# A Hyena layer, context attention and a quantized feed-forward, with residuals

A Trainium2 kernel in raw Bass, and a series of changes to it. Each change is traced through the code, then its result is given.

The kernel runs three stages one after another: `hyena` writes its normalized rows to `x1_dram`, `attention` adds its result in `x2` in SBUF, and `feed_forward` works on `x2` with weights quantized to -1, 0 and 1. Each stage gives every engine one instruction stream, and explicit semaphores order the streams. In `feed_forward` the 32 tiles of 128 tokens pass through a software pipeline: in step `i` vector forms the hidden values of tile `i` in `hid`, scalar scales and rounds tile `i - 1` in place, tensor transposes tile `i - 2` from `hid` and runs the down projection of tile `i - 3`. Rounding adds `MAGIC`, so the integer stands in the low half of each float, and `low_halves` hands only that half to the transpose. Buffers such as `hid`, `silu` and `hq_t` have slots chosen by the tile number, and waits on counts such as `ht_mm` and `h_ready` guard their reuse.

## The inputs

The reference program's inputs, by name, type and shape:

~~~text
x: float32 [4, 1024, 256]
ctx_1024: float32 [4, 64, 256]
L0_attn_w_in: float32 [768, 256]
L0_attn_b_in: float32 [768]
L0_attn_conv_w: float32 [768, 3]
L0_attn_conv_b: float32 [768]
L0_attn_w1: float32 [64, 33]
L0_attn_b1: float32 [64]
L0_attn_w2: float32 [512, 64]
L0_attn_b2: float32 [512]
L0_attn_filt_bias: float32 [2, 256]
L0_attn_filt_decay: float32 [2, 256]
L0_attn_w_out: float32 [256, 256]
L0_attn_b_out: float32 [256]
L0_xattn_W_q: float32 [256, 256]
L0_xattn_b_q: float32 [256]
L0_xattn_W_k: float32 [256, 256]
L0_xattn_b_k: float32 [256]
L0_xattn_W_v: float32 [256, 256]
L0_xattn_b_v: float32 [256]
L0_xattn_W_out: float32 [256, 256]
L0_xattn_b_out: float32 [256]
L0_ffn_w_gate: float32 [1024, 256]
L0_ffn_w_up: float32 [1024, 256]
L0_ffn_w_down: float32 [256, 1024]
~~~

## The kernel

This version passes the check below. Parts that the changes do not touch are left out, as marked.

~~~python
from contextlib import ExitStack
import numpy as np
import concourse.bass as bass
from concourse import mybir
F32 = mybir.dt.float32
BF16 = mybir.dt.bfloat16
I16 = mybir.dt.int16
ALU = mybir.AluOpType
ACT = mybir.ActivationFunctionType
AX_X = mybir.AxisListType.X
B, L, D = 4, 1024, 256
NTOK = B * L
NCTX = 64
HEADS, DH = 16, 16
INNER = 1024
ORDER = 2
EMB = 33
HID = 64
P = 128
DT = D // P
LN_EPS = 1e-5
FREQ = 10.0
N = 2 * L
Q = L // 4
MT = Q // P
ROOT_HALF = float(np.float32(np.sqrt(0.5)))
BANKS = 8
J_RES0, J_RES4 = 2, 3
COMPLEX_STEPS = {0: 2, 2: 1, 3: 5}
F_C0, F_SN0, F_S0, F_CN0, F_C4, F_S4 = 0, 2, 4, 6, 8, 10
F_COMPLEX = {2: 12, 1: 24, 5: 36}
F_BLOCKS = 48
I_COMPLEX = {2: 0, 1: 4 * 2 * Q, 5: 8 * 2 * Q}
I_RES0, I_RES4 = 12 * 2 * Q, 12 * 2 * Q + 2 * Q
I_COLS = 12 * 2 * Q + 4 * Q
MAGIC = 12582912.0
TWO_PI_HI = 6.28125
TWO_PI_MID = float(np.float32(2 * np.pi - 6.28125))
TWO_PI_LO = float(np.float32(2 * np.pi - 6.28125 - float(np.float32(2 * np.pi - 6.28125))))
PI_CLAMP = 3.1415925
G_OUT = 4
def shape_constants():
    m = np.arange(Q)
    def angle(g, k2):
        return 2 * np.pi * ((np.outer(m, g + 8 * k2)) % N) / N
    fwd = np.zeros((P, F_BLOCKS, P))
    def put(block, mat):
        for mt in range(MT):
            fwd[:, block + mt, :] = mat[mt * P:(mt + 1) * P]
# ... lines 50 to 91 left out
    def __init__(self, per_step, before=0):
        self.per_step, self.before, self.k, self.step = per_step, before, 0, 0
    def tick(self):
        self.k += 1
        return self.now()
    def now(self):
        return self.before + self.per_step * self.step + self.k
    def begin(self, step):
        self.step, self.k = step, 0
def hyena(nc, d, x1_dram):
    with ExitStack() as ctx:
        def sb(name, shape, dt=F32):
            return ctx.enter_context(nc.sbuf_tensor(name, shape, dt))
        def sem(name):
            return ctx.enter_context(nc.semaphore(name))
# ... lines 107 to 143 left out
        PS = [ctx.enter_context(nc.psum_tensor(f"bank{i}", [P, 512], F32)) for i in range(8)]
        FB, IB = PS[0:4], PS[4:8]
# ... lines 146 to 160 left out
        TILES = (4, 5, 0, 1, 2, 3)
        GROUPS = L // P // G_OUT
        def proj_bank(i):
            return (FB if i < 4 else IB)[i % 4]
        block = ctx.enter_context(nc.Block())
        @block.sync
        def _(sp):
# ... lines 168 to 178 left out
            def load_xt(b):
                sp.dma_start(xt_in[:], d["x_t"].rearrange("(t p) (b n) -> p t b n", p=P, n=L)[:, :, b, :])\
                    .then_inc(ld_xt, 16)
            def out_group(b, g):
                i = GROUPS * b + g
                rows = bass.ds(b * L + g * G_OUT * P, G_OUT * P)
                if not (isinstance(i, int) and i == 0):
                    sp.wait_ge(st_x1, 16 * i)
                sp.dma_start(x_tok[:], d["x"][rows, :].rearrange("(t p) n -> p t n", p=P)).then_inc(ld_xtok, 16)
                sp.wait_ge(x1_ready, i + 1)
                sp.dma_start(x1_dram[rows, :].rearrange("(t p) n -> p t n", p=P), x_tok[:]).then_inc(st_x1, 16)
            load_xt(0)
            sp.dma_start(inv_m[:], d["c_inv"]).then_inc(ld_inv, 16)
# ... lines 192 to 200 left out
            for g in range(GROUPS):
                out_group(B - 1, g)
            sp.wait_ge(st_x1, 16 * GROUPS * B)
        @block.tensor
        def _(pe):
# ... lines 206 to 297 left out
            for i in range(L // P):
                if i >= 4:
                    pe.wait_ge(h_used, i - 3)
                mm(FB[i % 4][:, :], hid[:, i * P:(i + 1) * P], w2, start=True, stop=True).then_inc(h_mm, 1)
            pe.wait_ge(ld_fwd, 16)
            for n in range(ORDER):
# ... lines 304 to 316 left out
            turn(v_t)
            pe.wait_ge(consts_set, 2)
            fwd(0)
            pe.wait_ge(ld_inv, 16)
            def batch(b, last_one, first):
                u = 2 * b
                inv(u, 0, first)
                inv(u, 1)
                if not last_one:
                    pe.wait_ge(ld_xt, 16 * (b + 2))
                    pe.wait_ge(prod_done, 8 * (u + 1))
                    if not first:
                        pe.wait_ge(out_used, 4 * b)
                    project(b + 1, 0, 4)
                    pe.wait_ge(res_evac, 12 * (b + 1) + 4)
                pe.wait_ge(gated, 2 * (u + 1))
                if last_one:
                    pe.wait_ge(prod_done, 8 * (u + 1))
                    pe.wait_ge(out_used, 4 * b)
                turn(x0_t)
                if not last_one:
                    pe.wait_ge(i_evac, 2 * (2 * u + 2))
                    pe.wait_ge(i2_free, 2 * u + 2)
                    project(b + 1, 4, 12)
                fwd(u + 1)
                if not last_one:
                    pe.wait_ge(res_evac, 12 * (b + 2))
                inv(u + 1, 0)
                if not last_one:
                    pe.wait_ge(conv_done, 6 * (b + 1) + 2)
                    pe.wait_ge(prod_done, 8 * (u + 2))
                    turn(v_t)
                inv(u + 1, 1)
                if not last_one:
                    fwd(u + 2)
                    pe.wait_ge(prod_done, 8 * (u + 3))
                pe.wait_ge(gated, 2 * (u + 2))
                out_project(b)
# ... lines 355 to 359 left out
        def _(act):
            fn = nc.scalar.activation
            seq = Ticks(0)
            act.wait_ge(ld_filter, 16 * 8)
            fn(decay_rate, decay_rate, ACT.Exp).then_inc(act_seq, 1)
            act.wait_ge(sin_arg, 1)
            fn(hid[0:HID, :], arg, ACT.Sin).then_inc(hid_ready, 1)
            act.wait_ge(act_seq, 1)
            for i in range(L // P):
                if i >= 2:
                    act.wait_ge(h_used, i - 1)
                fn(decay[:, i % 2, :], decay_rate, ACT.Exp, scale=neg_t[:, i:i + 1]).then_inc(decay_ready, 1)
            for n in range(ORDER):
                for q in range(4):
# ... lines 374 to 379 left out
            def evac_rows(b, t_from, t_to, first=False):
                for t in range(t_from, t_to):
# ... lines 382 to 390 left out
                    fn(dst, res[:, t % 2, 1:L + 1], ACT.Identity, bias=conv_b[:, TILES[t]:TILES[t] + 1],
                       scale=conv_w[:, TILES[t], 1:2]).then_inc(mid_tap, 1)
            def evac_turn(u):
                for a in range(2):
# ... lines 395 to 397 left out
            def evac_inverse(u, h, first=False):
# ... lines 399 to 401 left out
                act.wait_ge(inv_done, 4 * i + 2)
                fn(yq[:, 0:2, :], IB[I_0][:, :].rearrange("p (a m) -> p a m", a=2), ACT.Copy).then_inc(i_evac, 1)
                act.wait_ge(inv_done, 4 * i + 3)
                fn(yq[:, 2:4, :], IB[I_1][:, :].rearrange("p (a m) -> p a m", a=2), ACT.Copy).then_inc(i_evac, 1)
            act.wait_ge(ld_main, 16 * 7)
            act.wait_ge(consts_set, 2)
            act.wait_ge(z_ready, 4 * ORDER)
            evac_rows(0, 0, 6, first=True)
            evac_turn(0)
            def batch(b, last_one, first):
                u = 2 * b
                evac_inverse(u, 0, first)
                evac_inverse(u, 1)
                if not last_one:
                    if not first:
                        act.wait_ge(out_mm, 4 * b)
                    evac_rows(b + 1, 0, 2)
                act.wait_ge(z_ready, 4 * (u + ORDER) + 4)
                evac_turn(u + 1)
                if not last_one:
                    act.wait_ge(tr_done, 4 * (u + 2))
                    evac_rows(b + 1, 2, 6)
                evac_inverse(u + 1, 0)
                if not last_one:
                    act.wait_ge(z_ready, 4 * (u + 1 + ORDER) + 4)
                    evac_turn(u + 2)
                evac_inverse(u + 1, 1)
# ... lines 429 to 431 left out
            batch(B - 1, True, False)
        @block.gpsimd
        def _(pool):
            nc.gpsimd.memset(res[:], 0.0).then_inc(consts_set, 1)
            nc.gpsimd.memset(half_neg[:], -0.5).then_inc(consts_set, 1)
            def add_products(u, first=False):
                for j in range(BANKS):
                    pool.wait_ge(prod_done, 8 * u + j + 1)
                    if j == 0 and not first:
                        pool.wait_ge(inv_done, 8 * u)
                    s = 2 * (j % 2)
                    nc.gpsimd.tensor_tensor(spec_y[:, j, 0:D], prod[:, s, 0:D], prod[:, s + 1, D:2 * D], ALU.subtract)
                    nc.gpsimd.tensor_tensor(spec_y[:, j, D:2 * D], prod[:, s + 1, 0:D], prod[:, s, D:2 * D], ALU.add)\
                        .then_inc(y_ready, 1)
            def rstd_groups(b):
                for g in range(GROUPS):
                    pool.wait_ge(ld_xtok, 16 * (GROUPS * b + g + 1))
                    nc.gpsimd.tensor_tensor(x_tok[:], x_tok[:], b_out[:].unsqueeze(1).broadcast_to([P, G_OUT, D]),
                                            ALU.add).then_inc(biased, 1)
                    pool.wait_ge(var_ready, GROUPS * b + g + 1)
                    nc.gpsimd.tensor_tensor(rstd[:, :], rstd[:, :], half_neg[:, :], ALU.pow).then_inc(rstd_ready, 1)
            pool.wait_ge(z_ready, 4 * ORDER)
            pool.wait_ge(consts_set, 2)
            add_products(0, first=True)
            def batch(b, last_one):
                add_products(2 * b + 1)
                if not last_one:
                    add_products(2 * b + 2)
                rstd_groups(b)
            with pool.Fori(0, B - 1) as b:
                batch(b, False)
            batch(B - 1, True)
        @block.vector
        def _(dve):
            tt = nc.vector.tensor_tensor
            ts = nc.vector.tensor_scalar
            stt = nc.vector.scalar_tensor_tensor
            seq = Ticks(0)
            nc.vector.memset(hid[HID:HID + 1, :], 1.0).then_inc(hid_ready, 1)
            dve.wait_ge(ld_filter, 16 * 8)
            dve.wait_ge(hid_mm, 1)
# ... lines 473 to 481 left out
            for part in (TWO_PI_HI, TWO_PI_MID, TWO_PI_LO):
                stt(arg, turns, -part, arg, ALU.mult, ALU.add).then_inc(vec_seq, 1)
                dve.wait_ge(vec_seq, seq.tick())
            ts(arg, arg, PI_CLAMP, -PI_CLAMP, ALU.min, ALU.max).then_inc(sin_arg, 1)
            for i in range(L // P):
                dve.wait_ge(h_mm, i + 1)
# ... lines 488 to 493 left out
            def quarter_sums(x0, x1, x2, x3, s, n_seq):
# ... lines 495 to 501 left out
                dve.wait_ge(z_ready, 4 * s + 1)
                stt(z[:, ZA1], z[:, ZB2], ROOT_HALF, x0, ALU.mult, ALU.add).then_inc(vec_seq, 1); n_seq.tick()
                stt(z[:, ZB1], s13[:], ROOT_HALF, x2, ALU.mult, ALU.add).then_inc(z_ready, 1)
                stt(z[:, ZA5], z[:, ZB2], -ROOT_HALF, x0, ALU.mult, ALU.add).then_inc(vec_seq, 1); n_seq.tick()
                return stt(z[:, ZB5], s13[:], -ROOT_HALF, x2, ALU.mult, ALU.add).then_inc(z_ready, 1)
            for n in range(ORDER):
                if n:
                    dve.wait_ge(fwd_done, 4 * n)
                quarter_sums(*(h_time[:, 2 * a:2 * a + 2, n * D:(n + 1) * D] for a in range(4)), n, seq)
            def turned_sums(u):
                dve.wait_ge(fwd_done, 4 * (u + ORDER))
                dve.wait_ge(tr_done, 4 * u + 4)
                dve.wait_ge(xq_evac, 2 * u + 2)
                quarter_sums(xq[:, 0], xq[:, 1], FB[2][:, :].rearrange("p (m d) -> p m d", m=MT),
                             FB[3][:, :].rearrange("p (m d) -> p m d", m=MT), u + ORDER, seq)
            def products(u, n, first=False):
                for j in range(BANKS):
                    q = j // 2
                    if j % 2 == 0:
                        dve.wait_ge(fwd_done, 4 * (u + ORDER) + q + 1)
                    if not (first and j < 2):
                        dve.wait_ge(y_ready, 8 * u + j - 1)
                    s = 2 * (j % 2)
                    spectrum = FB[j % 4][:, :].rearrange("p (c d) -> p c d", c=2)
                    re = (spec_h0[:, n, :].rearrange("p (c d) -> p c d", c=2) if j == J_RES0
                          else spec_h[:, n, j, 0:D].unsqueeze(1).broadcast_to([P, 2, D]))
                    im = spec_h[:, n, j, D:2 * D].unsqueeze(1).broadcast_to([P, 2, D])
                    tt(prod[:, s, :].rearrange("p (c d) -> p c d", c=2), spectrum, re, ALU.mult)
                    tt(prod[:, s + 1, :].rearrange("p (c d) -> p c d", c=2), spectrum, im, ALU.mult)\
                        .then_inc(prod_done, 1)
            def quarters_out(u, h, gate, dst, turned=None):
# ... lines 533 to 551 left out
                dve.wait_ge(vec_seq, seq.now() - 2)
                stt(yq[:, 1, :], ef[:, 0, :], ROOT_HALF, prod[:, 3, Q:2 * Q], ALU.mult, ALU.add).then_inc(vec_seq, 1)
                seq.tick()
                stt(yq[:, 3, :], ef[:, 1, :], -ROOT_HALF, prod[:, 2, Q:2 * Q], ALU.mult, ALU.add).then_inc(vec_seq, 1)
                dve.wait_ge(vec_seq, seq.tick())
                if turned is not None:
                    dve.wait_ge(tr_done, turned)
                tt(dst, yq[:].rearrange("p a m -> p (a m)"), gate, ALU.mult).then_inc(gated, 1)
            def convolve(b, t_from, t_to):
                for t in range(t_from, t_to):
                    dst = (v_t[:, t, :] if t < 2 else x0_t[:, t - 2, :] if t < 4 else x1_t[:, b % 2, t - 4, :])
                    w = TILES[t]
                    dve.wait_ge(mid_tap, 6 * b + t + 1)
                    stt(dst, res[:, t % 2, 0:L], conv_w[:, w, 0:1], dst, ALU.mult, ALU.add).then_inc(vec_seq, 1)
                    dve.wait_ge(vec_seq, seq.tick())
                    stt(dst, res[:, t % 2, 2:L + 2], conv_w[:, w, 2:3], dst, ALU.mult, ALU.add).then_inc(conv_done, 1)
            def norm_out(b):
                for g in range(GROUPS):
                    i = GROUPS * b + g
                    dve.wait_ge(biased, i + 1)
                    for k in range(G_OUT // 2):
                        n = G_OUT // 2 * g + k
                        dve.wait_ge(out_mm, 4 * b + n + 1)
                        rows = x_tok[:, 2 * k:2 * k + 2, :]
                        tt(rows, FB[n][:, :].rearrange("p (t d) -> p t d", t=2), rows, ALU.add).then_inc(out_used, 1)
                        dve.wait_ge(out_used, 4 * b + n + 1)
                        for t in range(2 * k, 2 * k + 2):
                            nc.vector.bn_stats(stats[:, t, :], x_tok[:, t, :]).then_inc(vec_seq, 1); seq.tick()
                    dve.wait_ge(vec_seq, seq.now())
                    tt(mom[:, 0], stats[:, :, 1], stats[:, :, 4], ALU.add).then_inc(vec_seq, 1); seq.tick()
                    tt(mom[:, 1], stats[:, :, 1], stats[:, :, 4], ALU.subtract).then_inc(vec_seq, 1); seq.tick()
                    tt(mom[:, 2], stats[:, :, 2], stats[:, :, 5], ALU.add).then_inc(vec_seq, 1); seq.tick()
                    dve.wait_ge(vec_seq, seq.now())
                    ts(mean[:], mom[:, 0], 0.5, None, ALU.mult).then_inc(vec_seq, 1); seq.tick()
                    tt(mom[:, 1], mom[:, 1], mom[:, 1], ALU.mult).then_inc(vec_seq, 1); seq.tick()
                    ts(mom[:, 2], mom[:, 2], 1.0 / D, LN_EPS, ALU.mult, ALU.add).then_inc(vec_seq, 1); seq.tick()
                    dve.wait_ge(vec_seq, seq.now())
                    stt(rstd[:], mom[:, 1], 0.25, mom[:, 2], ALU.mult, ALU.add).then_inc(var_ready, 1)
                    dve.wait_ge(rstd_ready, i + 1)
                    for t in range(G_OUT):
                        last = ts(x_tok[:, t, :], x_tok[:, t, :], mean[:, t:t + 1], rstd[:, t:t + 1],
                                  ALU.subtract, ALU.mult)
                    last.then_inc(x1_ready, 1)
            dve.wait_ge(ld_main, 16 * 7)
            dve.wait_ge(consts_set, 2)
            convolve(0, 0, 6)
            turned_sums(0)
            products(0, 0, first=True)
            def batch(b, last_one):
                u = 2 * b
                gate1 = x1_t[:, b % 2, :, :]
                dve.wait_ge(conv_done, 6 * (b + 1))
                for h in range(2):
                    quarters_out(u, h, x0_t[:, h, :], x0_t[:, h, :])
                if not last_one:
                    convolve(b + 1, 0, 2)
                turned_sums(u + 1)
                if not last_one:
                    convolve(b + 1, 2, 6)
                products(u + 1, 1)
                quarters_out(u + 1, 0, gate1[:, 0, :], v_t[:, 0, :], None if last_one else 4 * (u + 3))
                if not last_one:
                    turned_sums(u + 2)
                quarters_out(u + 1, 1, gate1[:, 1, :], v_t[:, 1, :])
                if not last_one:
                    products(u + 2, 0)
                norm_out(b)
# ... lines 619 to 626 left out
PER_BATCH = 78
TILES_ALL = NTOK // P
CH = 4
CHUNKS = TILES_ALL // CH
CHUNKS_B = L // P // CH
HALF = INNER // 2
PAIRS = HEADS // 2
HEADS_T = P // DH
PV_W = 2 * DH + 2
FT = INNER // P
QMAX = 127.0
CLIP = 1e-5
def attention(nc, d, x1_dram, x2, w_gate, w_up, w_down, w_mean):
    with ExitStack() as ctx:
        def sb(name, shape, dt=F32):
            return ctx.enter_context(nc.sbuf_tensor(name, shape, dt))
        def sem(name):
            return ctx.enter_context(nc.semaphore(name))
        def psum(name, cols):
            return ctx.enter_context(nc.psum_tensor(name, [P, cols], F32))
        SET_UP = 3
# ... lines 648 to 716 left out
        def _(pe):
# ... lines 718 to 732 left out
            def turn_x(c, t):
                if t == 0:
                    pe.wait_ge(ld_xa, 16 * (c + 1))
                    if not (isinstance(c, int) and c == 0):
                        pe.wait_ge(q_evac, DT * c)
                for k in range(CH):
                    last = transpose(ps_a[t][:, k * P:(k + 1) * P], xa[:, k, t * P:(t + 1) * P], ident[:])
                last.then_inc(tr_x, 1)
# ... lines 741 to 784 left out
            def step(c, k, pb, first=False, last_chunk=False, only_tail=False):
                j = c * CH + k
                if not only_tail:
                    scores(c // CHUNKS_B, c, k, j)
                if not (first and k < 2):
                    turn_context(j - 2, k)
                if not (only_tail and k > 0):
                    if not (first and k < 1):
                        turn_prob(j - 1, k - 1)
                if not (first and k < 2):
                    project(j - 2)
                if not (last_chunk or only_tail):
                    if k < DT:
                        turn_x(c + 1, k)
                    if k == CH - 1:
                        queries(c + 1)
                if not (first and k < 1) and not (only_tail and k > 0):
                    values(pb, j - 1)
# ... lines 803 to 813 left out
            def weight_sums():
                pe.wait_ge(w_sums, 3)
                mm(ps_pv[:, 504:507], ones[:], w_sum[:], start=True, stop=True).then_inc(w_total, 1)
            chunk(0, first=True)
            with pe.Fori(1, CHUNKS - 1) as c:
# ... lines 819 to 823 left out
        def _(act):
# ... lines 825 to 837 left out
            def evac_x(c, t):
                if not (isinstance(c, int) and c == 0):
                    act.wait_ge(q_mm, DT * c)
                act.wait_ge(tr_x, DT * c + t + 1)
                fn(x_t[:, t, :], ps_a[t][:, :], ACT.Copy).then_inc(xt_evac, 1)
            def evac_q(c):
                if not (isinstance(c, int) and c == 0):
                    act.wait_ge(s_mm, CH * c)
                for t in range(DT):
                    act.wait_ge(q_mm, DT * c + t + 1)
                    fn(q_t[:, t, :], ps_a[t][:, :], ACT.Identity, bias=bq[:, t:t + 1]).then_inc(q_evac, 1)
            def step(c, k, first=False, last_chunk=False, only_tail=False):
                j = c * CH + k
                if not (first and k < 2):
                    act.wait_ge(ct_mm, j - 1)
                    if not (first and k == 2):
                        act.wait_ge(wo_mm, j - 2)
                    fn(c_t[:], ps_wo[:, 0:D].rearrange("p (t n) -> p t n", t=DT), ACT.Copy).then_inc(ct_evac, 1)
                if not (first and k < 1) and not (only_tail and k > 0):
                    act.wait_ge(pt_mm, j)
                    if not (first and k == 1):
                        act.wait_ge(pv_mm, j - 1)
                    fn(prob_t[:], ps_pt[:], ACT.Copy).then_inc(pt_evac, 1)
                if not (last_chunk or only_tail):
                    if k < DT:
                        evac_x(c + 1, k)
                    if k == CH - 1:
                        evac_q(c + 1)
                if not only_tail:
                    act.wait_ge(shifted, j + 1)
                    fn(prob[:, k % 2, :], prob[:, k % 2, :], ACT.Exp, scale=DH ** -0.5).then_inc(exp_done, 1)
            for t in range(DT):
                evac_x(0, t)
            evac_q(0)
            for k in range(CH):
                if k == CH - 1:
                    act.wait_ge(ld_w, 48)
                    for i in range(3):
                        if i:
                            act.wait_ge(w_sums, i)
                        fn(w_abs[:], w_raw[:, i, :], ACT.Abs, accum_out=w_sum[:, i:i + 1]).then_inc(w_sums, 1)
                step(0, k, first=True)
            with act.Fori(1, CHUNKS - 1) as c:
# ... lines 881 to 886 left out
        @block.gpsimd
        def _(pool):
            nc.gpsimd.memset(ones[:], 1.0).then_inc(set_up, 1)
            nc.gpsimd.memset(half_neg[:], -0.5).then_inc(set_up, 1)
            nc.gpsimd.memset(zeros[:], 0.0).then_inc(set_up, 1)
            def add_bias(c):
                rows = x2[:, bass.ds(c * CH, CH), :]
                nc.gpsimd.tensor_tensor(rows, rows, bo[:].unsqueeze(1).broadcast_to([P, CH, D]), ALU.add)\
                    .then_inc(biased, 1)
            def rstd_of(c):
                pool.wait_ge(var_ready, c + 1)
                nc.gpsimd.tensor_tensor(rstd[:], rstd[:], half_neg[:], ALU.pow).then_inc(rstd_ready, 1)
            pool.wait_ge(ld_kv, 16 * KV_LOADS)
            pool.wait_ge(ld_x2_first, 16)
            add_bias(0)
            pool.wait_ge(ld_x2, 16 * (CHUNKS - 1))
            add_bias(1)
            add_bias(2)
            pool.wait_ge(w_scaled, 1)
            for i, dst in enumerate((w_gate, w_up, w_down)):
                w = w_raw[:, i, :]
                nc.gpsimd.tensor_scalar(w, w, w_scale[:, i:i + 1], MAGIC, ALU.mult, ALU.add).then_inc(w_seq, 1)
                pool.wait_ge(w_seq, 3 * i + 1)
                nc.gpsimd.tensor_scalar(w, w, MAGIC, -1.0, ALU.subtract, ALU.max).then_inc(w_seq, 1)
                pool.wait_ge(w_seq, 3 * i + 2)
                nc.gpsimd.tensor_scalar(dst[:].rearrange("p t n -> p (t n)"), w, 1.0, None, ALU.min)\
                    .then_inc(w_seq, 1)
# ... lines 914 to 920 left out
        def _(dve):
# ... lines 922 to 936 left out
            def weight_scales():
                dve.wait_ge(w_total, 1)
                ts(w_mean[:], ps_pv[:, 504:507], 1.0 / (D * INNER), CLIP, ALU.mult, ALU.max).then_inc(w_floor, 1)
                dve.wait_ge(w_floor, 1)
                nc.vector.reciprocal(w_scale[:], w_mean[:]).then_inc(w_scaled, 1)
            def shift(j, k):
                dve.wait_ge(s_mm, j + 1)
                sc = ps_score[:].rearrange("p (h n) -> p h n", n=NCTX)
                nc.vector.tensor_reduce(peak[:, k % 2, :], sc, AX_X, ALU.max).then_inc(peaked, 1)
                dve.wait_ge(peaked, j + 1)
                if not (isinstance(j, int) and j < 2):
                    dve.wait_ge(pt_mm, j - 1)
                tt(prob[:, k % 2, :].rearrange("p (h n) -> p h n", n=NCTX), sc,
                   peak[:, k % 2, :].unsqueeze(2).broadcast_to([P, HEADS, NCTX]), ALU.subtract).then_inc(shifted, 1)
            def invert_sums(j, k):
                dve.wait_ge(pv_mm, j + 1)
                pv = ps_pv[:, 0:PAIRS * PV_W].rearrange("p (h n) -> p h n", n=PV_W)
                nc.vector.reciprocal(inv_sum[:, k % 2], pv[:, :, 2 * DH:PV_W]).then_inc(summed, 1)
            def normalize(j, k):
# ... lines 956 to 959 left out
                tt(ctx_tok[:, k % 2, :].rearrange("p (h r n) -> p h r n", r=2, n=DH),
                   pv[:, :, 0:2 * DH].rearrange("p h (r n) -> p h r n", r=2),
                   inv_sum[:, k % 2].unsqueeze(3).broadcast_to([P, PAIRS, 2, DH]), ALU.mult).then_inc(normed, 1)
            def add_residual(c, j, k):
                dve.wait_ge(wo_mm, j + 1)
                if k == 0:
                    dve.wait_ge(biased, c + 1)
                tile = x2[:, bass.ds(j, 1), :].rearrange("p a n -> p (a n)")
                tt(tile, ps_wo[:, D:2 * D], tile, ALU.add).then_inc(added, 1)
            def row_stats(j, k):
                tile = x2[:, bass.ds(j, 1), :].rearrange("p a n -> p (a n)")
                nc.vector.bn_stats(stats[:, k, :], tile).then_inc(stat, 1)
            def aggregate(c):
# ... lines 973 to 980 left out
                dve.wait_ge(aggregated, 6 * c + 6)
                stt(rstd[:], mom[:, 1], 0.25, mom[:, 2], ALU.mult, ALU.add).then_inc(var_ready, 1)
            def norm_chunk(c):
                dve.wait_ge(rstd_ready, c + 1)
# ... lines 985 to 988 left out
            def step(c, k, first=False, only_tail=False):
                j = c * CH + k
                if not only_tail:
                    shift(j, k)
                if not (first and k < 2):
                    if k == 2:
                        norm_chunk(c - 1) if not first else None
                    add_residual(c, j - 2, (k - 2) % CH)
                if first and k == CH - 1:
                    weight_scales()
                if not (first and k < 2):
                    dve.wait_ge(added, j - 1)
                if not (first and k < 1) and not (only_tail and k > 0):
                    invert_sums(j - 1, k - 1)
                if not (first and k < 2):
                    row_stats(j - 2, (k - 2) % CH)
                    if k == 1:
                        aggregate(c - 1)
                if not (first and k < 1) and not (only_tail and k > 0):
                    normalize(j - 1, k - 1)
# ... lines 1009 to 1016 left out
KV_LOADS = 6 + 4 + 6
def feed_forward(nc, d, x2, w_gate, w_up, w_down, w_mean, out):
    with ExitStack() as ctx:
        def sb(name, shape, dt=F32):
            return ctx.enter_context(nc.sbuf_tensor(name, shape, dt))
        def sem(name):
            return ctx.enter_context(nc.semaphore(name))
        def psum(name, cols, dt=F32):
            return ctx.enter_context(nc.psum_tensor(name, [P, cols], dt))
        SET_UP = 2
        ident_f = sb("f_ident_f", [P, P])
        ident = sb("f_ident", [P, P], BF16)
        half_neg = sb("f_half_neg", [P, CH])
        x_peak = sb("x_peak", [P, CH]); x_inv = sb("x_inv", [P, CH]); x_scale = sb("x_scale", [P, CH])
        gate_back = sb("gate_back", [P, CH]); up_back = sb("up_back", [P, CH])
        xq_f = sb("xq_f", [P, 2, D]); xq_t = sb("xq_t", [P, 2, DT, P], BF16)
        silu = sb("silu", [P, 2, INNER])
        hid = sb("hid", [P, 2, INNER])
        h_peak = sb("h_peak", [P, CH]); h_inv = sb("h_inv", [P, CH]); h_scale = sb("h_scale", [P, CH])
        down_back = sb("down_back", [P, CH])
        hq_t = sb("hq_t", [P, 2, FT, P], BF16)
        stats = sb("f_stats", [P, CH, 6]); mom = sb("f_mom", [P, 3, CH]); mean = sb("f_mean", [P, CH]); rstd = sb("f_rstd", [P, CH])
        magic = sb("magic", [P, 1])
        ps_gate = [psum(f"ps_gate{n}", HALF) for n in range(2)]
        ps_up = [psum(f"ps_up{n}", HALF) for n in range(2)]
        ps_xt = psum("ps_xt", 1024, BF16)
        ps_ht = psum("ps_ht", 1024, BF16)
        ps_down = psum("ps_down", 512)
        ld = sem("f_ld"); set_up = sem("f_set_up"); ident_ready = sem("f_ident_ready")
        x_seq = sem("x_seq"); back = sem("back"); back_down = sem("back_down"); x_scaled = sem("x_scaled"); x_rounded = sem("x_rounded")
# ... lines 1047 to 1052 left out
        LAST = TILES_ALL - 1
        def live(i, lag):
            return not isinstance(i, int) or 0 <= i + lag <= LAST
        def below(i, n):
            return isinstance(i, int) and i < n
        def chunks(engine, step):
            for k in range(CH):
                step(0, k)
            with engine.Fori(1, CHUNKS - 1) as c:
                for k in range(CH):
                    step(c, k)
            for k in range(CH):
                step(CHUNKS - 1, k)
            for k in range(3):
                step(CHUNKS, k)
# ... lines 1068 to 1077 left out
        def _(pe):
            mm, transpose = nc.tensor.matmul, nc.tensor.transpose
            def low_halves(rows):
                return rows.bitcast(BF16).rearrange("p (n two) -> p n two", two=2)[:, :, 0]
            def turn_x(i, k):
                pe.wait_ge(x_rounded, i + 1)
                if not below(i, 1):
                    pe.wait_ge(xt_evac, i)
                for t in range(DT):
                    last = transpose(ps_xt[:, t * P:(t + 1) * P], low_halves(xq_f[:, k % 2, t * P:(t + 1) * P]), ident[:])
                last.then_inc(xt_mm, 1)
            def gate_up(i, k):
                pe.wait_ge(xt_evac, i + 1)
                for n in range(2):
                    for ps, w, free in ((ps_gate, w_gate, silu_done), (ps_up, w_up, h_ready)):
                        if not below(i, 1):
                            pe.wait_ge(free, 2 * i + n - 1)
                        for t in range(DT):
                            last = mm(ps[n][:, :], xq_t[:, k % 2, t, :], w[:, t, n * HALF:(n + 1) * HALF],
                                      start=(t == 0), stop=(t == DT - 1))
                        last.then_inc(gu_mm, 1)
            def turn_hidden(i, k):
                pe.wait_ge(h_rounded, i + 1)
                if not below(i, 1):
                    pe.wait_ge(ht_evac, i)
                for t in range(FT):
                    last = transpose(ps_ht[:, t * P:(t + 1) * P], low_halves(hid[:, k % 2, t * P:(t + 1) * P]), ident[:])
                last.then_inc(ht_mm, 1)
            def down(i, k):
                pe.wait_ge(ht_evac, i + 1)
                if not below(i, 1):
                    pe.wait_ge(added, i)
                for t in range(FT):
                    last = mm(ps_down[:, 0:D], hq_t[:, k % 2, t, :], w_down[:, t, :], start=(t == 0), stop=(t == FT - 1))
                last.then_inc(down_mm, 1)
            def step(c, k):
                i = c * CH + k
                if live(i, 0):
                    gate_up(i, k)
                if live(i, -3):
                    down(i - 3, k + 1)
                if live(i, -2):
                    turn_hidden(i - 2, k)
                if live(i, 1):
                    turn_x(i + 1, k + 1)
            pe.wait_ge(ident_ready, 1)
            turn_x(0, 0)
            chunks(pe, step)
        @block.scalar
        def _(act):
            fn = nc.scalar.activation
            def evac_x(i, k):
                act.wait_ge(xt_mm, i + 1)
                if not below(i, 2):
                    act.wait_ge(gu_mm, 4 * (i - 1))
                fn(xq_t[:, k % 2].rearrange("p t n -> p (t n)"), ps_xt[:, 0:D].bitcast(I16), ACT.Copy).then_inc(xt_evac, 1)
            def gate(i, k):
                act.wait_ge(back, 2 * (i + 1))
                for n in range(2):
                    act.wait_ge(gu_mm, 4 * i + 2 * n + 1)
                    if not below(i, 2):
                        act.wait_ge(h_ready, 2 * (i - 2) + n + 1)
                    fn(silu[:, k % 2, n * HALF:(n + 1) * HALF], ps_gate[n][:, :], ACT.Silu,
                       scale=gate_back[:, k:k + 1]).then_inc(silu_done, 1)
            def round_hidden(i, k):
                act.wait_ge(h_scaled, i + 1)
                fn(hid[:, k % 2, :], hid[:, k % 2, :], ACT.Identity, scale=h_scale[:, k % CH:k % CH + 1],
                   bias=magic[:, 0:1]).then_inc(h_rounded, 1)
            def evac_hidden(i, k):
                act.wait_ge(ht_mm, i + 1)
                if not below(i, 2):
                    act.wait_ge(down_mm, i - 1)
                fn(hq_t[:, k % 2].rearrange("p t n -> p (t n)"), ps_ht[:].bitcast(I16), ACT.Copy).then_inc(ht_evac, 1)
            def step(c, k):
                i = c * CH + k
                if live(i, -1):
                    round_hidden(i - 1, (k - 1) % CH)
                if live(i, 0):
                    gate(i, k)
                if live(i, -2):
                    evac_hidden(i - 2, k)
                if live(i, 1):
                    evac_x(i + 1, k + 1)
            act.wait_ge(set_up, SET_UP)
            evac_x(0, 0)
            chunks(act, step)
        @block.gpsimd
        def _(pool):
            nc.gpsimd.memset(half_neg[:], -0.5).then_inc(set_up, 1)
            nc.gpsimd.memset(magic[:], MAGIC).then_inc(set_up, 1)
            with pool.Fori(0, CHUNKS) as c:
                pool.wait_ge(var_ready, c + 1)
                nc.gpsimd.tensor_tensor(rstd[:], rstd[:], half_neg[:], ALU.pow).then_inc(rstd_ready, 1)
        @block.vector
        def _(dve):
            tt, ts, stt = nc.vector.tensor_tensor, nc.vector.tensor_scalar, nc.vector.scalar_tensor_tensor
            recip, reduce = nc.vector.reciprocal, nc.vector.tensor_reduce
            def x_scales(c):
                reduce(x_peak[:], x2[:, bass.ds(c * CH, CH), :], AX_X, ALU.max, apply_absolute_value=True)\
                    .then_inc(x_seq, 1)
                dve.wait_ge(x_seq, 3 * c + 1)
                ts(x_peak[:], x_peak[:], CLIP, None, ALU.max).then_inc(x_seq, 1)
                dve.wait_ge(x_seq, 3 * c + 2)
                recip(x_inv[:], x_peak[:]).then_inc(x_seq, 1)
                dve.wait_ge(x_seq, 3 * c + 3)
                ts(x_scale[:, :], x_inv[:], QMAX, None, ALU.mult).then_inc(x_scaled, 1)
            def round_x(i, k):
                if not below(i, 2):
                    dve.wait_ge(xt_mm, i - 1)
                ts(xq_f[:, k % 2, :], x2[:, bass.ds(i, 1), :].rearrange("p a n -> p (a n)"),
                   x_scale[:, k % CH:k % CH + 1], MAGIC, ALU.mult, ALU.add).then_inc(x_rounded, 1)
                for w, dst in enumerate((gate_back, up_back)):
                    ts(dst[:, k % CH:k % CH + 1], x_peak[:, k % CH:k % CH + 1], w_mean[:, w:w + 1], 1.0 / QMAX,
                       ALU.mult, ALU.mult).then_inc(back, 1)
            def hidden(i, k):
                dve.wait_ge(back, 2 * (i + 1))
                if not below(i, 2):
                    dve.wait_ge(ht_mm, i - 1)
                for n in range(2):
                    cols = slice(n * HALF, (n + 1) * HALF)
                    dve.wait_ge(gu_mm, 4 * i + 2 * n + 2)
                    dve.wait_ge(silu_done, 2 * i + n + 1)
                    stt(hid[:, k % 2, cols], ps_up[n][:, :], up_back[:, k:k + 1], silu[:, k % 2, cols],
                        ALU.mult, ALU.mult).then_inc(h_ready, 1)
                dve.wait_ge(h_ready, 2 * (i + 1))
                reduce(h_peak[:, k:k + 1], hid[:, k % 2, :], AX_X, ALU.max, apply_absolute_value=True)\
                    .then_inc(h_seq, 1)
            def floor_peak(i, k):
                dve.wait_ge(h_seq, 3 * i + 1)
                ts(h_peak[:, k:k + 1], h_peak[:, k:k + 1], CLIP, None, ALU.max).then_inc(h_seq, 1)
            def hidden_scales(i, k):
                dve.wait_ge(h_seq, 3 * i + 2)
                recip(h_inv[:, k:k + 1], h_peak[:, k:k + 1]).then_inc(h_seq, 1)
                dve.wait_ge(h_seq, 3 * i + 3)
                ts(h_scale[:, k:k + 1], h_inv[:, k:k + 1], QMAX, None, ALU.mult).then_inc(h_scaled, 1)
                ts(down_back[:, k:k + 1], h_peak[:, k:k + 1], w_mean[:, 2:3], 1.0 / QMAX, ALU.mult, ALU.mult)\
                    .then_inc(back_down, 1)
            def add_residual(i, k):
                dve.wait_ge(down_mm, i + 1)
                dve.wait_ge(back_down, i + 1)
                tile = x2[:, bass.ds(i, 1), :].rearrange("p a n -> p (a n)")
                stt(tile, ps_down[:, 0:D], down_back[:, k:k + 1], tile, ALU.mult, ALU.add).then_inc(added, 1)
            def row_stats(i, k):
                tile = x2[:, bass.ds(i, 1), :].rearrange("p a n -> p (a n)")
                nc.vector.bn_stats(stats[:, k, :], tile).then_inc(stat, 1)
            def aggregate(c):
# ... lines 1224 to 1231 left out
                dve.wait_ge(aggregated, 6 * c + 6)
                stt(rstd[:], mom[:, 1], 0.25, mom[:, 2], ALU.mult, ALU.add).then_inc(var_ready, 1)
            def norm_chunk(c):
                dve.wait_ge(rstd_ready, c + 1)
# ... lines 1236 to 1239 left out
            def step(c, k):
                i = c * CH + k
                if live(i, 0):
                    hidden(i, k)
                if live(i, -3):
                    add_residual(i - 3, (k + 1) % CH)
                    dve.wait_ge(added, i - 2)
                if live(i, 0):
                    floor_peak(i, k)
                if live(i, -3):
                    row_stats(i - 3, (k + 1) % CH)
                if live(i, 0):
                    hidden_scales(i, k)
                if k == 2 and not below(i, CH):
                    aggregate(c - 1)
                if k == 3 and not below(i, CH):
                    norm_chunk(c - 1)
                if live(i, 2):
                    if k == 2:
                        x_scales(c + 1)
                        dve.wait_ge(x_scaled, c + 2)
                    round_x(i + 2, k + 2)
            dve.wait_ge(ld, 16)
            nc.vector.tensor_copy(ident[:], ident_f[:]).then_inc(ident_ready, 1)
            x_scales(0)
            dve.wait_ge(x_scaled, 1)
# ... lines 1266 to 1269 left out
def program(nc, d, out):
    x1_dram = nc.dram_tensor("x1_scratch", [NTOK, D], F32).ap()
    hyena(nc, d, x1_dram)
    with ExitStack() as ctx:
        def sb(name, shape, dt=F32):
            return ctx.enter_context(nc.sbuf_tensor(name, shape, dt))
# ... lines 1276 to 1280 left out
def lay_out(i):
    def t(a):
        return a.T
    def cols(a, n):
        return a.reshape(n, P).T
    x, cx = i["x"].reshape(NTOK, D), i["ctx_1024"].reshape(B * NCTX, D)
# ... lines 1287 to 1300 left out
def kernel(**inputs):
# ... lines 1302 to 1306 left out
    for name, a in {**laid, **shape_constants()}.items():
        a = np.ascontiguousarray(a)
        arrays[f"in_{name}"] = a
        d[name] = nc.dram_tensor(f"in_{name}", list(a.shape), mybir.dt.from_np(a.dtype), kind="ExternalInput").ap()
    out = nc.dram_tensor("out_0", [NTOK, D], F32, kind="ExternalOutput").ap()
# ... lines 1312 to 1315 left out
~~~

## The check

Each version is built for the chip and then run in the instruction-level simulator with its race detector on. The run must end, and the outputs must be finite and agree with the reference within bounds. A version can fail by a data race (a PSUM bank conflict among them), a semaphore race, a deadlock, NaN or inf, wrong values, a read of memory that it has not written, or a refusal by the build. The simulator fills memory that was never written with NaN and refuses most reads of bytes that still belong to an earlier tile.

## Change 1, to the kernel above

~~~diff
--- before.py
+++ after.py
@@ -445,13 +445,10 @@
                         .then_inc(y_ready, 1)
             def rstd_groups(b):
                 for g in range(GROUPS):
-                    pool.wait_ge(ld_xtok, 16 * (GROUPS * b + g + 1))
-                    nc.gpsimd.tensor_tensor(x_tok[:], x_tok[:], b_out[:].unsqueeze(1).broadcast_to([P, G_OUT, D]),
-                                            ALU.add).then_inc(biased, 1)
                     pool.wait_ge(var_ready, GROUPS * b + g + 1)
                     nc.gpsimd.tensor_tensor(rstd[:, :], rstd[:, :], half_neg[:, :], ALU.pow).then_inc(rstd_ready, 1)
             pool.wait_ge(z_ready, 4 * ORDER)
-            pool.wait_ge(consts_set, 2)
+            pool.wait_ge(consts_set, 3)
             add_products(0, first=True)
             def batch(b, last_one):
                 add_products(2 * b + 1)
@@ -568,7 +565,7 @@
             def norm_out(b):
                 for g in range(GROUPS):
                     i = GROUPS * b + g
-                    dve.wait_ge(biased, i + 1)
+                    dve.wait_ge(ld_xtok, 16 * (i + 1))
                     for k in range(G_OUT // 2):
                         n = G_OUT // 2 * g + k
                         dve.wait_ge(out_mm, 4 * b + n + 1)
@@ -593,7 +590,7 @@
                                   ALU.subtract, ALU.mult)
                     last.then_inc(x1_ready, 1)
             dve.wait_ge(ld_main, 16 * 7)
-            dve.wait_ge(consts_set, 2)
+            dve.wait_ge(consts_set, 3)
             convolve(0, 0, 6)
             turned_sums(0)
             products(0, 0, first=True)
@@ -1031,7 +1028,7 @@
         gate_back = sb("gate_back", [P, CH]); up_back = sb("up_back", [P, CH])
         xq_f = sb("xq_f", [P, 2, D]); xq_t = sb("xq_t", [P, 2, DT, P], BF16)
         silu = sb("silu", [P, 2, INNER])
-        hid = sb("hid", [P, 2, INNER])
+        hid = sb("hid", [P, CH, INNER])
         h_peak = sb("h_peak", [P, CH]); h_inv = sb("h_inv", [P, CH]); h_scale = sb("h_scale", [P, CH])
         down_back = sb("down_back", [P, CH])
         hq_t = sb("hq_t", [P, 2, FT, P], BF16)
@@ -1101,7 +1098,7 @@
                 if not below(i, 1):
                     pe.wait_ge(ht_evac, i)
                 for t in range(FT):
-                    last = transpose(ps_ht[:, t * P:(t + 1) * P], low_halves(hid[:, k % 2, t * P:(t + 1) * P]), ident[:])
+                    last = transpose(ps_ht[:, t * P:(t + 1) * P], low_halves(hid[:, k % CH, t * P:(t + 1) * P]), ident[:])
                 last.then_inc(ht_mm, 1)
             def down(i, k):
                 pe.wait_ge(ht_evac, i + 1)
@@ -1114,10 +1111,10 @@
                 i = c * CH + k
                 if live(i, 0):
                     gate_up(i, k)
+                if live(i, -2):
+                    turn_hidden(i - 2, (k - 2) % CH)
                 if live(i, -3):
                     down(i - 3, k + 1)
-                if live(i, -2):
-                    turn_hidden(i - 2, k)
                 if live(i, 1):
                     turn_x(i + 1, k + 1)
             pe.wait_ge(ident_ready, 1)
@@ -1141,7 +1138,7 @@
                        scale=gate_back[:, k:k + 1]).then_inc(silu_done, 1)
             def round_hidden(i, k):
                 act.wait_ge(h_scaled, i + 1)
-                fn(hid[:, k % 2, :], hid[:, k % 2, :], ACT.Identity, scale=h_scale[:, k % CH:k % CH + 1],
+                fn(hid[:, k % CH, :], hid[:, k % CH, :], ACT.Identity, scale=h_scale[:, k % CH:k % CH + 1],
                    bias=magic[:, 0:1]).then_inc(h_rounded, 1)
             def evac_hidden(i, k):
                 act.wait_ge(ht_mm, i + 1)
@@ -1150,14 +1147,14 @@
                 fn(hq_t[:, k % 2].rearrange("p t n -> p (t n)"), ps_ht[:].bitcast(I16), ACT.Copy).then_inc(ht_evac, 1)
             def step(c, k):
                 i = c * CH + k
-                if live(i, -1):
-                    round_hidden(i - 1, (k - 1) % CH)
                 if live(i, 0):
                     gate(i, k)
                 if live(i, -2):
                     evac_hidden(i - 2, k)
                 if live(i, 1):
                     evac_x(i + 1, k + 1)
+                if live(i, -1):
+                    round_hidden(i - 1, (k - 1) % CH)
             act.wait_ge(set_up, SET_UP)
             evac_x(0, 0)
             chunks(act, step)
@@ -1191,16 +1188,16 @@
                        ALU.mult, ALU.mult).then_inc(back, 1)
             def hidden(i, k):
                 dve.wait_ge(back, 2 * (i + 1))
-                if not below(i, 2):
-                    dve.wait_ge(ht_mm, i - 1)
+                if not below(i, CH):
+                    dve.wait_ge(ht_mm, i - CH + 1)
                 for n in range(2):
                     cols = slice(n * HALF, (n + 1) * HALF)
                     dve.wait_ge(gu_mm, 4 * i + 2 * n + 2)
                     dve.wait_ge(silu_done, 2 * i + n + 1)
-                    stt(hid[:, k % 2, cols], ps_up[n][:, :], up_back[:, k:k + 1], silu[:, k % 2, cols],
+                    stt(hid[:, k % CH, cols], ps_up[n][:, :], up_back[:, k:k + 1], silu[:, k % 2, cols],
                         ALU.mult, ALU.mult).then_inc(h_ready, 1)
                 dve.wait_ge(h_ready, 2 * (i + 1))
-                reduce(h_peak[:, k:k + 1], hid[:, k % 2, :], AX_X, ALU.max, apply_absolute_value=True)\
+                reduce(h_peak[:, k:k + 1], hid[:, k % CH, :], AX_X, ALU.max, apply_absolute_value=True)\
                     .then_inc(h_seq, 1)
             def floor_peak(i, k):
                 dve.wait_ge(h_seq, 3 * i + 1)
~~~

The change drops the gpsimd addition of `b_out` to `x_tok`, raises two `consts_set` waits to 3, gives `hid` CH slots, and reorders the tensor and scalar steps of `feed_forward`. Two things are to be checked: whether the increments of `consts_set` reach the 3 that gpsimd and vector wait for, and whether `b_out` still enters the rows that `norm_out` normalizes.

`consts_set` is raised by `nc.gpsimd.memset(res[:], 0.0).then_inc(consts_set, 1)` and by `nc.gpsimd.memset(half_neg[:], -0.5).then_inc(consts_set, 1)`. That makes 2, the count that tensor and scalar still ask for with `wait_ge(consts_set, 2)`. The diff adds no third increment. gpsimd therefore stops at `pool.wait_ge(consts_set, 3)`, ahead of `add_products(0, first=True)`, and vector stops at `dve.wait_ge(consts_set, 3)`, ahead of `convolve(0, 0, 6)`.

Both memsets lie behind gpsimd in its own stream, so the count stays at 2 for ever. `norm_out` never starts and never raises `x1_ready`, and no `sp.wait_ge(x1_ready, i + 1)` on the sync queue can be met. The run cannot end.

The removed `tensor_tensor` was the addition of `b_out` to `x_tok`. `norm_out` now waits for `ld_xtok` and adds only `FB[n]` to the loaded rows, so `b_out` is missing before the statistics are taken. That second fault would give wrong values, but vector is parked before it reaches a row.

Verdict: it deadlocks.

Result: the version deadlocked.

~~~text
DeadlockException: Deadlock detected!
simulate(): machine quiescent with 37 timeline(s) still parked — deadlock:
  The program has branches, so an instruction said to be still to come may never run.
  Core 0: PL is stuck at I-1712 (EventSemaphore, just before kernel.py:443): consts_set (Sem107) is 2 and must be >= 3. Everything found on this core that adds to it has run; PL I-1709 (Memset, kernel.py:436) is the last in program order.
  Core 0: DVE is stuck at I-1955 (EventSemaphore, just before kernel.py:562): consts_set (Sem107) is 2 and must be >= 3. Everything found on this core that adds 
~~~

## Change 2, to the kernel above

~~~diff
--- before.py
+++ after.py
@@ -1031,7 +1031,7 @@
         gate_back = sb("gate_back", [P, CH]); up_back = sb("up_back", [P, CH])
         xq_f = sb("xq_f", [P, 2, D]); xq_t = sb("xq_t", [P, 2, DT, P], BF16)
         silu = sb("silu", [P, 2, INNER])
-        hid = sb("hid", [P, 2, INNER])
+        hid = sb("hid", [P, CH, INNER])
         h_peak = sb("h_peak", [P, CH]); h_inv = sb("h_inv", [P, CH]); h_scale = sb("h_scale", [P, CH])
         down_back = sb("down_back", [P, CH])
         hq_t = sb("hq_t", [P, 2, FT, P], BF16)
@@ -1101,7 +1101,7 @@
                 if not below(i, 1):
                     pe.wait_ge(ht_evac, i)
                 for t in range(FT):
-                    last = transpose(ps_ht[:, t * P:(t + 1) * P], low_halves(hid[:, k % 2, t * P:(t + 1) * P]), ident[:])
+                    last = transpose(ps_ht[:, t * P:(t + 1) * P], low_halves(hid[:, k % CH, t * P:(t + 1) * P]), ident[:])
                 last.then_inc(ht_mm, 1)
             def down(i, k):
                 pe.wait_ge(ht_evac, i + 1)
@@ -1114,10 +1114,10 @@
                 i = c * CH + k
                 if live(i, 0):
                     gate_up(i, k)
+                if live(i, -2):
+                    turn_hidden(i - 2, (k - 2) % CH)
                 if live(i, -3):
                     down(i - 3, k + 1)
-                if live(i, -2):
-                    turn_hidden(i - 2, k)
                 if live(i, 1):
                     turn_x(i + 1, k + 1)
             pe.wait_ge(ident_ready, 1)
@@ -1141,7 +1141,7 @@
                        scale=gate_back[:, k:k + 1]).then_inc(silu_done, 1)
             def round_hidden(i, k):
                 act.wait_ge(h_scaled, i + 1)
-                fn(hid[:, k % 2, :], hid[:, k % 2, :], ACT.Identity, scale=h_scale[:, k % CH:k % CH + 1],
+                fn(hid[:, k % CH, :], hid[:, k % CH, :], ACT.Identity, scale=h_scale[:, k % CH:k % CH + 1],
                    bias=magic[:, 0:1]).then_inc(h_rounded, 1)
             def evac_hidden(i, k):
                 act.wait_ge(ht_mm, i + 1)
@@ -1150,14 +1150,14 @@
                 fn(hq_t[:, k % 2].rearrange("p t n -> p (t n)"), ps_ht[:].bitcast(I16), ACT.Copy).then_inc(ht_evac, 1)
             def step(c, k):
                 i = c * CH + k
-                if live(i, -1):
-                    round_hidden(i - 1, (k - 1) % CH)
                 if live(i, 0):
                     gate(i, k)
                 if live(i, -2):
                     evac_hidden(i - 2, k)
                 if live(i, 1):
                     evac_x(i + 1, k + 1)
+                if live(i, -1):
+                    round_hidden(i - 1, (k - 1) % CH)
             act.wait_ge(set_up, SET_UP)
             evac_x(0, 0)
             chunks(act, step)
@@ -1191,16 +1191,16 @@
                        ALU.mult, ALU.mult).then_inc(back, 1)
             def hidden(i, k):
                 dve.wait_ge(back, 2 * (i + 1))
-                if not below(i, 2):
-                    dve.wait_ge(ht_mm, i - 1)
+                if not below(i, CH):
+                    dve.wait_ge(ht_mm, i - CH + 1)
                 for n in range(2):
                     cols = slice(n * HALF, (n + 1) * HALF)
                     dve.wait_ge(gu_mm, 4 * i + 2 * n + 2)
                     dve.wait_ge(silu_done, 2 * i + n + 1)
-                    stt(hid[:, k % 2, cols], ps_up[n][:, :], up_back[:, k:k + 1], silu[:, k % 2, cols],
+                    stt(hid[:, k % CH, cols], ps_up[n][:, :], up_back[:, k:k + 1], silu[:, k % 2, cols],
                         ALU.mult, ALU.mult).then_inc(h_ready, 1)
                 dve.wait_ge(h_ready, 2 * (i + 1))
-                reduce(h_peak[:, k:k + 1], hid[:, k % 2, :], AX_X, ALU.max, apply_absolute_value=True)\
+                reduce(h_peak[:, k:k + 1], hid[:, k % CH, :], AX_X, ALU.max, apply_absolute_value=True)\
                     .then_inc(h_seq, 1)
             def floor_peak(i, k):
                 dve.wait_ge(h_seq, 3 * i + 1)
~~~

The change gives `hid` CH slots in place of two, relaxes the `ht_mm` wait in `hidden`, and moves `turn_hidden` before `down` and `round_hidden` to the end of the scalar step. Two things are to be checked: whether `ht_mm` at `i - CH + 1` covers the last read of the slot that `hidden` rewrites, and whether the reordered steps leave no cycle of waits among the engines.

`hidden` for tile `i` writes slot `i % 4`, since `k % CH` equals `i % 4`. `round_hidden(i - 1, (k - 1) % CH)` and `turn_hidden(i - 2, (k - 2) % CH)` address their tiles' slots by the same rule. The slot's former user is tile `i - 4`, and its last reader is that tile's 8 transposes, whose last one raises `ht_mm` by 1. The Trainium skill's TensorE page states that matmuls complete in program order, so `ht_mm` at `i - CH + 1 = i - 3` means that tiles 0 to `i - 4` are read. Tiles 0 to 3 meet fresh slots and need no wait.

In step `i` tensor needs `h_rounded` at `i - 1`, `ht_evac` at `i - 2`, `xt_evac` at `i + 1`, `silu_done` and `h_ready` up to `2 * i`, `added` at `i - 3` and `x_rounded` at `i + 2`; scalar and vector raise all of these by step `i - 1`. Scalar's step `i` needs tensor's step `i`, and `h_scaled` at `i` from vector's step `i - 1`. Vector's step `i` needs tensor and scalar through step `i`. Each wait points backwards in this order, so no cycle forms.

Verdict: it passes the check.

Result: the version passed the check.

## Change 3, to the kernel above

~~~diff
--- before.py
+++ after.py
@@ -1031,7 +1031,7 @@
         gate_back = sb("gate_back", [P, CH]); up_back = sb("up_back", [P, CH])
         xq_f = sb("xq_f", [P, 2, D]); xq_t = sb("xq_t", [P, 2, DT, P], BF16)
         silu = sb("silu", [P, 2, INNER])
-        hid = sb("hid", [P, 2, INNER])
+        hid = sb("hid", [P, CH, INNER])
         h_peak = sb("h_peak", [P, CH]); h_inv = sb("h_inv", [P, CH]); h_scale = sb("h_scale", [P, CH])
         down_back = sb("down_back", [P, CH])
         hq_t = sb("hq_t", [P, 2, FT, P], BF16)
@@ -1101,7 +1101,7 @@
                 if not below(i, 1):
                     pe.wait_ge(ht_evac, i)
                 for t in range(FT):
-                    last = transpose(ps_ht[:, t * P:(t + 1) * P], low_halves(hid[:, k % 2, t * P:(t + 1) * P]), ident[:])
+                    last = transpose(ps_ht[:, t * P:(t + 1) * P], low_halves(hid[:, k % CH, t * P:(t + 1) * P]), ident[:])
                 last.then_inc(ht_mm, 1)
             def down(i, k):
                 pe.wait_ge(ht_evac, i + 1)
@@ -1114,10 +1114,10 @@
                 i = c * CH + k
                 if live(i, 0):
                     gate_up(i, k)
+                if live(i, -2):
+                    turn_hidden(i - 2, (k - 2) % CH)
                 if live(i, -3):
                     down(i - 3, k + 1)
-                if live(i, -2):
-                    turn_hidden(i - 2, k)
                 if live(i, 1):
                     turn_x(i + 1, k + 1)
             pe.wait_ge(ident_ready, 1)
@@ -1141,7 +1141,7 @@
                        scale=gate_back[:, k:k + 1]).then_inc(silu_done, 1)
             def round_hidden(i, k):
                 act.wait_ge(h_scaled, i + 1)
-                fn(hid[:, k % 2, :], hid[:, k % 2, :], ACT.Identity, scale=h_scale[:, k % CH:k % CH + 1],
+                fn(hid[:, k % CH, :], hid[:, k % CH, :], ACT.Identity, scale=h_scale[:, k % CH:k % CH + 1],
                    bias=magic[:, 0:1]).then_inc(h_rounded, 1)
             def evac_hidden(i, k):
                 act.wait_ge(ht_mm, i + 1)
~~~

The change gives `hid` CH slots, indexes it by `k % CH` in `turn_hidden` and `round_hidden`, and reorders the tensor step, with `hidden` left as it was. Two things are to be checked: whether the reordered steps leave no cycle of waits among the engines, and whether `round_hidden` and `turn_hidden` address the `hid` slot that `hidden` wrote for the same tile.

In the diff only the tensor step changes its order; scalar still calls `round_hidden(i - 1, (k - 1) % CH)` first in step `i`. That call needs `h_scaled` at `i`, which vector raises in step `i - 1`. `turn_hidden` for tile `i - 2` needs `h_rounded` at `i - 1`, from scalar's step `i - 1`, and `hidden` for tile `i` needs `ht_mm` at `i - 1`, from tensor's step `i`. With tensor, scalar and vector taken in that order within a step, each of these waits points backwards, so there is no cycle.

`hidden` still writes `hid[:, k % 2, cols]` and reduces `hid[:, k % 2, :]`, so vector uses slots 0 and 1 only. `round_hidden` works on `hid[:, k % CH, :]`. Tiles 0 and 1 agree on slots 0 and 1. For tile 2, vector writes slot 0, raises `h_scaled` to 3, and scalar then reads slot 2.

No instruction of `feed_forward` has written slot 2 of `hid` by then. Its bytes are left from an earlier stage's tensor, and then the simulator refuses the read, or were never written, and then they hold NaN. On a chip tile 2 would be rounded and transposed from those stray bytes.

Verdict: it reads memory that it has not written, or goes out of bounds.

Result: the version read memory that it had not written, or went out of bounds.

~~~text
RuntimeError: Attempt to read data for sbuf tensor hid (id: 88) accessed memory that's potentially conflicting with
  - spec_h (line 104, 
~~~

## Change 4, on top of change 2

~~~diff
--- before.py
+++ after.py
@@ -1191,8 +1191,8 @@
                        ALU.mult, ALU.mult).then_inc(back, 1)
             def hidden(i, k):
                 dve.wait_ge(back, 2 * (i + 1))
-                if not below(i, CH):
-                    dve.wait_ge(ht_mm, i - CH + 1)
+                if not below(i, 2):
+                    dve.wait_ge(ht_mm, i - 1)
                 for n in range(2):
                     cols = slice(n * HALF, (n + 1) * HALF)
                     dve.wait_ge(gu_mm, 4 * i + 2 * n + 2)
~~~

The change makes `hidden` wait for `ht_mm` at `i - 1` from tile 2 on, in place of `i - CH + 1` from tile CH on, while `hid` keeps CH slots. Two things are to be checked: whether `turn_hidden` for tile `i - 2` can finish without anything that follows this wait on vector, and whether the wait covers the last read of the slot that `hidden` rewrites.

`hidden` for tile `i` now needs `ht_mm` at `i - 1`, which the last transpose of tile `i - 2` raises in tensor's step `i`. Ahead of it stands `gate_up(i, k)`, which needs `h_ready` up to `2 * i`, `silu_done` up to `2 * i` and `xt_evac` at `i + 1`: `hidden`, `gate` and `evac_x` of step `i - 1`. `turn_hidden` itself needs `ht_evac` at `i - 2`, from `evac_hidden` in scalar's step `i - 1`, and `h_rounded` at `i - 1`.

That last count comes from `round_hidden` of tile `i - 2` at the end of scalar's step `i - 1`, after `h_scaled` at `i - 1` from vector's step `i - 2`. Everything asked of vector lies in its step `i - 1` or before, so it has been issued ahead of the new wait, and the wait closes no cycle.

With CH = 4 slots, tile `i` rewrites the slot of tile `i - 4`. `ht_mm` at `i - 1` counts tiles 0 to `i - 2` as transposed, which includes `i - 4`. Tiles 0 and 1 skip the wait and write slots 0 and 1 for the first time.

Verdict: it passes the check.

Result: the version passed the check.
